# A change to a kernel

A Trainium2 kernel in raw Bass. Each change is traced through the code before it is run; then its result is given, and at the end why.

## The inputs

From the reference program:

~~~python
kernel_name = 'mk_adaln_d1_jaxref_r8_998096'
_drawn_inputs = setup_inputs
def setup_inputs(seed: int=0):
    np.random.seed(seed)
    _w = jnp.asarray
    def _L0_attn_setup():
        import jax, jax.numpy as jnp
        import numpy as np
        D_MODEL = 128
        NUM_HEADS = 16
        D_K = D_MODEL // NUM_HEADS
        ROPE_THETA = 10000.0
        def _apply_rope(t):
            S, dk = (t.shape[-2], t.shape[-1])
            inv_freq = 1.0 / ROPE_THETA ** (jnp.arange(0, dk, 2) / dk)
            angles = jnp.outer(jnp.arange(S), inv_freq)
            cos = jnp.repeat(jnp.cos(angles), 2, axis=-1).astype(t.dtype)
            sin = jnp.repeat(jnp.sin(angles), 2, axis=-1).astype(t.dtype)
            t_even = t[..., 0::2]
            t_odd = t[..., 1::2]
            t_rot = jnp.stack([-t_odd, t_even], axis=-1).reshape(t.shape)
            return t * cos + t_rot * sin
        key = jax.random.key(seed)
        kx, kq, kk, kv, ko = jax.random.split(key, 5)
        B, S = (4, 256)
        std = (2.0 / (D_MODEL + D_MODEL)) ** 0.5
        def w(k):
            return jax.random.truncated_normal(k, -3.0, 3.0, (D_MODEL, D_MODEL), jnp.float32) * std
        return {'x': jax.random.normal(kx, (B, S, D_MODEL), jnp.float32), 'Wq': w(kq), 'Wk': w(kk), 'Wv': w(kv), 'Wo': w(ko)}
    _L0_attn_in = _L0_attn_setup()
    def _L0_ffn_setup():
        import jax, jax.numpy as jnp
        import numpy as np
        import math
        N_EXP = 8
        TOP_K = 2
        CAPACITY_FACTOR = 1.25
        def _capacity(num_tokens):
            cap = math.floor(TOP_K * CAPACITY_FACTOR * num_tokens / N_EXP)
            cap += cap % 2
            return int(cap)
        key = jax.random.key(seed)
        k1, k2, k3, k4 = jax.random.split(key, 4)
        B, C, d = (4, 128, 128)
        x = jax.random.normal(k1, (B, C, d), dtype=jnp.float32)
        w_g = jax.random.normal(k2, (d, N_EXP), dtype=jnp.float32) * 0.02
        c_fc = jax.random.normal(k3, (N_EXP, d, 4 * d), dtype=jnp.float32) * 0.02
        c_proj = jax.random.normal(k4, (N_EXP, 4 * d, d), dtype=jnp.float32) * 0.02
        return {'x': x, 'w_g': w_g, 'c_fc': c_fc, 'c_proj': c_proj}
    _L0_ffn_in = _L0_ffn_setup()
    _L0_c = _w((lambda *s: np.random.randn(*s).astype(np.float32) * 0.05)(1, 128))
    _L0_wmod = _w((lambda *s: np.random.randn(*s).astype(np.float32) * 0.05)(128, 6 * 128) * 128 ** (-0.5))
    _d = {'L0_attn_x': _L0_attn_in['x'], 'L0_attn_Wq': _L0_attn_in['Wq'], 'L0_attn_Wk': _L0_attn_in['Wk'], 'L0_attn_Wv': _L0_attn_in['Wv'], 'L0_attn_Wo': _L0_attn_in['Wo'], 'L0_ffn_w_g': _L0_ffn_in['w_g'], 'L0_ffn_c_fc': _L0_ffn_in['c_fc'], 'L0_ffn_c_proj': _L0_ffn_in['c_proj'], 'L0_c': _L0_c, 'L0_wmod': _L0_wmod}
    _x0 = _d['L0_attn_x']
    _d['L0_attn_x'] = jax.random.normal(jax.random.fold_in(jax.random.key(seed), 1), (1, 2048, 128), dtype=_x0.dtype)
    del _x0
    return _d
def setup_inputs(seed=0):
    import zlib
    import numpy as np
    out = dict(_drawn_inputs(seed))
    spreads = {}
    factors = {'L0_attn_Wq': 2.929,
     'L0_attn_Wk': 2.835,
     'L0_ffn_w_g': 6.83,
     'L0_ffn_c_fc': 6.067,
     'L0_ffn_c_proj': 5.962}
    for name, (base, spread) in spreads.items():
        noise = np.random.default_rng([zlib.crc32(name.encode()), seed]).standard_normal(out[name].shape)
        drawn = base * np.exp(spread * noise) if base else spread * noise
        out[name] = jnp.asarray(drawn.astype(out[name].dtype))
    for name, factor in factors.items():
        out[name] = (out[name] * factor).astype(out[name].dtype)
    return out
~~~

## The kernel

This version passes the check below. Parts that the changes do not touch are left out, as marked.

~~~python
import numpy as np
import concourse.bass as bass
from concourse import mybir
from contextlib import ExitStack
P = 128
S = 2048
D = 128
H = 16
DK = D // H
NT = S // P
QB = 512
NB = S // QB
TB = QB // P
GH = 4
NG = H // GH
NU = NB * NG
NPAIR = H // 2
E = 8
TOPK = 2
F = 4 * D
NF = F // P
CAP = 2 * int(1.25 * S) // E
CT = CAP // P
NSLOT = E * CAP
ROW = D + 2
NOWHERE = 1e6
SCALE = float(DK) ** -0.5
EPS = 1e-5
TERMS = [(0, 0), (0, 1), (1, 0), (1, 1), (0, 2), (2, 0)]
ROWS = DK * len(TERMS)
KROWS = ROWS + 3
NW = 4
PR = 16
RINGLESS = ("ln", "score", "av", "evac", "maxend", "h2", "scatter")
def units():
    return [(b, g) for b in range(NB) for g in range(NG)]
def max_pieces(u):
    b, _ = units()[u]
    pieces = []
    for i in range(TB * b, TB * (b + 1)):
        pieces += [((j,), i, k0, QB) for k0 in range(0, QB * b, QB) for j in range(GH)]
        keys = P * (i + 1) - QB * b
        n = QB // keys
        pieces += [(tuple(range(j, min(j + n, GH))), i, QB * b, keys) for j in range(0, GH, n)]
    return pieces
def epilogue(b):
    return ([("norm", b, t) for t in range(TB)] + [("ot", b), ("wo", b), ("h2", b), ("h2t", b), ("logit", b), ("rank", b)]
            + [("scatter", b, n) for n in range(TOPK * TB)])
def projections(b):
    return [("q", b), ("qr", b), ("k", b), ("kr", b), ("v", b)]
EXPAND = {3: 2, 4: 3}
COST = {"mod": (400, "dve", 3000), "xt": (500, "act", 660), "q": (860, "dve", 610), "qr": (860, "dve", 4300),
        "k": (860, "dve", 610), "kr": (860, "dve", 1300), "v": (860, "act", 480), "negmax": (30, "act", 200),
        "norm": (430, "dve", 500), "ot": (430, "act", 480), "wo": (860, "dve", 2100), "h2": (0, "dve", 1100),
        "h2t": (430, "act", 660), "logit": (900, "dve", 1800), "rank": (220, "dve", 4500), "scatter": (0, None, 0),
        "ln": (0, "dve", 3000), "maxend": (0, "dve", 180), "evac": (0, "act", 480)}
SIGNAL = 250
AFTER = {"norm": 0, "ot": 100, "wo": 100, "h2": 1700, "h2t": 100, "logit": 100, "rank": 500, "scatter": 1500}
def make_plan():
    plan = [("ln", 0), ("xt", 0), ("mod", 0)] + projections(0)[:4] + [("ln", 1), ("xt", 1), ("v", 0), ("ln", 2), ("ln", 3)]
    clock = {"pe": 0.0, "dve": 0.0, "act": 0.0}
    released = [0.0] * NW
    exped = []
    later = []
    pieces = [(u, n) for u in range(NU) for n in range(len(max_pieces(u)))]
    tiles = [(u, kt, j) for u in range(NU) for kt in range(TB * (units()[u][0] + 1)) for j in range(GH)]
    rows_at = {0: 0.0}
    neg_at = {}
    avs = []
    evac_at = 0.0
    piece = tile = 0
    def at(time, step):
        later.append((time, len(later) + len(plan), step))
        later.sort()
    def then(steps, time):
        if steps:
            at(time, steps)
    def emit(step):
        kind = step[0]
        ring = kind not in RINGLESS
        if kind == "max":
            heads, i, k0, keys = max_pieces(step[1])[step[2]]
            ends = k0 + keys == P * (i + 1)
            pe = len(heads) * (keys / 2.4 + 3 + 56 * ends)
            who, cost = "dve", len(heads) * keys / 0.96 + 62
        elif kind == "score":
            pe, who, cost = (QB - first_column(step[1], step[2])) / 2.4 + 3, "act", 0
            cost = (QB - first_column(step[1], step[2])) / 1.2 + 55
        elif kind == "av":
            pe, who, cost = 2 * (QB - first_column(step[1], step[2])) / 2.4 + 66, None, 0
        else:
            pe, who, cost = COST[kind]
        start = clock["pe"]
        if ring:
            start = max(start, released[-NW] + SIGNAL)
        if kind == "score" and len(exped) >= 3:
            start = max(start, exped[-3] + SIGNAL)
        end = start + pe
        clock["pe"] = end
        over = end
        if who:
            over = clock[who] = max(clock[who], end + SIGNAL) + cost
        if ring:
            released.append(over)
        plan.append(step)
        return over
    def done(step, over):
        kind = step[0]
        if kind == "kr":
            b = step[1]
            rows_at[b] = over + 15500
        elif kind == "negmax":
            neg_at[step[1]] = over + 9500
    sequences = [(0, [("mod", 1)]), (2000, projections(1)[:4] + [("xt", 2), ("v", 1), ("xt", 3)]),
                 (45000, projections(2)), (70000, projections(3))]
    for time, steps in sequences:
        then(steps, time)
    scores_of = -1
    while piece < len(pieces) or tile < len(tiles) or avs:
        now = clock["pe"]
        held = lambda st: (st[0] == "negmax" and st[1] >= 2 and scores_of < st[1] - 2) or (
            st == ("norm", 0, 0) and ("v", NB - 1) not in plan) or (
            st[0] == "scatter" and scores_of < max(EXPAND) + 3)
        due = [x for x in later if x[0] <= now and not held(x[2][0])]
        if due:
            x = due[0]
            later.remove(x)
            steps = x[2]
            over = emit(steps[0])
            done(steps[0], over)
            if steps[1:]:
                nxt = steps[1]
                gap = AFTER.get(nxt[0], 500)
                then(steps[1:], (over if nxt[0] != "norm" else clock["pe"]) + gap)
            continue
        options = []
        if avs:
            u, kt, ready = avs[0]
            if kt == 0:
                ready = max(ready, evac_at)
            options.append((max(now, ready + SIGNAL), 0, "av"))
        if piece < len(pieces):
            u, n = pieces[piece]
            b = units()[u][0]
            ok = u <= max(scores_of, 0) + 2 and b in rows_at and (b < 2 or scores_of > NG * (b - 1) - 1 or
                                                                   tiles[tile][0] >= NG * (b - 1))
            if ok:
                options.append((max(now, rows_at[b], released[-NW] + SIGNAL), 1 if clock["dve"] <= clock["act"] + 500 else 3, "max"))
        if tile < len(tiles):
            u, kt, j = tiles[tile]
            room = not avs or tile - (GH * sum_kt(avs[0])) < PR
            if u in neg_at and room and not (len(avs) >= 4):
                options.append((max(now, neg_at[u], (exped[-3] if len(exped) >= 3 else 0) + SIGNAL), 2, "score"))
        waits = [x[0] for x in later if not held(x[2][0])]
        if waits and (not options or min(waits) < min(o[0] for o in options)):
            clock["pe"] = max(now + 1, min(waits))
            continue
        assert options, (plan[-5:], later)
        first = min(o[0] for o in options)
        what = min((o[1], o[2]) for o in options if o[0] <= first + 40)[1]
        if what == "av":
            u, kt, _ = avs.pop(0)
            emit(("av", u, kt))
            if kt == TB * (units()[u][0] + 1) - 1:
                evac_at = emit(("evac", u))
                b = units()[u][0]
                if u % NG == NG - 1 and b < NB - 1:
                    then(epilogue(b), evac_at)
        elif what == "max":
            u, n = pieces[piece]
            clock["pe"] = max(now, rows_at[units()[u][0]])
            emit(("max", u, n))
            piece += 1
            if piece == len(pieces) or pieces[piece][0] > u:
                over = emit(("maxend", u))
                at(over + 2500, [("negmax", u)])
        else:
            u, kt, j = tiles[tile]
            clock["pe"] = max(now, neg_at[u])
            exped.append(emit(("score", u, kt, j)))
            scores_of = u
            tile += 1
            if j == GH - 1:
                avs.append((u, kt, exped[-1] + 1200 + (1500 if kt >= TB * units()[u][0] else 0)))
    for x in later:
        plan += x[2]
    return plan + epilogue(NB - 1)
def sum_kt(av):
    u, kt, _ = av
    return sum(TB * (b + 1) for b, _ in units()[:u]) + kt
def first_column(u, kt):
    return P * max(0, kt - TB * units()[u][0])
class Steps:
    def __init__(self):
        self.plan = make_plan()
        self.ring = {s: n for n, s in enumerate(x for x in self.plan if x[0] not in RINGLESS)}
        self.tile = {}
        for s in self.plan:
            if s[0] == "score":
                self.tile[s[1:]] = len(self.tile)
        self.diag = {}
        for s in self.plan:
            if s[0] == "score" and s[2] >= TB * units()[s[1]][0]:
                self.diag[s[1:]] = len(self.diag) + 1
def block_kernel(nc, x, Wq, Wk, Wv, Wo, w_g, c_fc, c_proj, c, wmod, cos_t, sin_t, pad_t, out):
    f32, bf16, u32 = mybir.dt.float32, mybir.dt.bfloat16, mybir.dt.uint32
    ALU, ACT, AX = mybir.AluOpType, mybir.ActivationFunctionType, mybir.AxisListType
    st = Steps()
    plan, ring = st.plan, st.ring
    NRING = len(ring)
    q_rows = nc.dram_tensor("q_rows", (H, ROWS, S), bf16)
    k_rows = nc.dram_tensor("k_rows", (H, ROWS, S), bf16)
    m_rows = nc.dram_tensor("m_rows", (NU, 3 * TB * GH, P), bf16)
    slots_x = nc.dram_tensor("slots_x", (NSLOT, ROW), f32)
    parts_y = nc.dram_tensor("parts_y", (TOPK * S, D), f32)
    ctx = ExitStack()
    with ctx:
        def sb(name, shape, dt=f32):
            return ctx.enter_context(nc.sbuf_tensor(name, shape, dt))
        def sem(name):
            return ctx.enter_context(nc.semaphore(name))
        X = sb("X", [P, NT, D])
        XN = sb("XN", [P, NT, ROW])
        hT = sb("hT", [P, S])
        KS = sb("KS", [P, NPAIR, S], bf16)
        QP = sb("QP", [P, 2, NPAIR, 2, QB], bf16)
        VX = sb("VX", [P, NT, H, DK + 1])
        PRB = sb("PRB", [P, PR, QB])
        part_set = sb("part_set", [P, 2, 2, 3, QB], bf16)
        CS = sb("CS", [P, 2, S])
        W1 = CS[:, :, :].rearrange("p a s -> p (a s)").rearrange("p (e f) -> p e f", e=E)
        W2 = sb("W2", [P, E, NF, D])
        OT = sb("OT", [P, NG, QB])
        RT = sb("RT", [P, 2, 3, QB])
        wsb = sb("wsb", [P, 6, D])
        wg = sb("wg", [P, E])
        wm = PRB[:, 0:2, :].rearrange("p a b -> p (a b)")[:, 0:6 * D]
        MODB = sb("MODB", [P, 2, D])
        modT = sb("modT", [P, 4])
        ccol = sb("ccol", [P, 4])
        silu_b = sb("silu_b", [P, P])
        sign = sb("sign", [P, D])
        stats = sb("stats", [P, NT, 6])
        mv = sb("mv", [P, 2, NT, 2])
        veps = sb("veps", [P, NT])
        half = sb("half", [P, NT])
        rstd = sb("rstd", [P, 2, NT])
        ident = sb("ident", [P, P])
        identb = sb("identb", [P, P], bf16)
        causal = sb("causal", [P, P], bf16)
        before = sb("before", [P, P])
        ones = sb("ones", [P, P])
        mpart = sb("mpart", [P, 2, GH * TB, NB])
        mx = sb("mx", [P, 2, GH * TB])
        nm = sb("nm", [P, 2, 3, GH * TB])
        nmp = sb("nmp", [P, 2, 3, GH * TB], bf16)
        mrow = sb("mrow", [3 * GH * TB, 2, P], bf16)
        rl = sb("rl", [P, 2, H])
        LG = sb("LG", [P, TB, E])
        T8 = sb("T8", [P, TB, 8])
        I8 = sb("I8", [P, TB, 8], u32)
        io = sb("io", [P, E])
        idxf = sb("idxf", [P, TOPK, TB])
        OH = sb("OH", [P, E, TOPK, TB])
        incl = sb("incl", [P, E, TOPK, TB])
        restart = sb("restart", [P, E, TOPK, TB])
        count = sb("count", [P, E, TOPK])
        first = sb("first", [P, E, TB])
        OH_rank = sb("OH_rank", [P, E * TOPK * TB])
        rk = sb("rk", [P, TOPK, TB])
        taken = sb("taken", [P, TB])
        keep = sb("keep", [P, TOPK, TB])
        slotf = sb("slotf", [P, 3, TOPK, TB])
        put_at = sb("put_at", [P, 2, TOPK * TB], u32)
        back_to = sb("back_to", [P, E, CT], u32)
        row_id = sb("row_id", [P, TOPK, NT])
        row_u = sb("row_u", [P, TOPK, NT], u32)
        wt = sb("wt", [P, 3, TB])
        rt_flat = RT[:, :, :, :].rearrange("p a b n -> p (a b n)")
        empty = rt_flat[:, 0:CT * ROW].rearrange("p (t d) -> p t d", t=CT)
        XK = rt_flat[:, 4 * QB:4 * QB + TB * ROW].rearrange("p (t d) -> p t d", t=TB)
        On = rt_flat[:, 2 * QB:3 * QB].rearrange("p (t d) -> p t d", t=TB)
        OnT = rt_flat[:, 3 * QB:4 * QB]
        flat = KS[:, :, :].rearrange("p a s -> p (a s)").bitcast(f32)
        XB = flat[:, 0:2 * CT * ROW].rearrange("p (n t d) -> p n t d", n=2, t=CT)
        XBT = flat[:, 3 * CAP:5 * CAP].rearrange("p (n s) -> p n s", n=2)
        YB = flat[:, 5 * CAP:7 * CAP].rearrange("p (n t d) -> p n t d", n=2, t=CT)
        flatq = QP[:, :, :, :, :].rearrange("p c h a s -> p (c h a s)").bitcast(f32)
        HG = flatq[:, 0:2 * NF * CAP].rearrange("p (n f s) -> p n f s", n=2, f=NF)
        GY = PRB[:, :, :].rearrange("p a b -> p (a b)")[:, 0:TOPK * NT * D].rearrange("p (k t d) -> p k t d", k=TOPK, t=NT)
        WK = ctx.enter_context(nc.psum_tensor("work", [P, NW, QB], f32))
        SC = [ctx.enter_context(nc.psum_tensor(f"score{i}", [P, QB], f32)) for i in range(3)]
        AV = ctx.enter_context(nc.psum_tensor("av", [P, QB], f32))
        qp_zero = sem("qp_zero")
        w_in, mod_in, ones_in, w2_in, w1_in = (
            sem(n) for n in ("w_in", "mod_in", "ones_in", "w2_in", "w1_in"))
        x_in = [sem(f"x_in{b}") for b in range(NB)]
        rope_in = [sem(f"rope_in{b}") for b in range(NB)]
        wm_in, wqk_in = sem("wm_in"), sem("wqk_in")
        first_part, first_rest = sem("first_part"), sem("first_rest")
        wg_in, zero_out, parts_zero = sem("wg_in"), sem("zero_out"), sem("parts_zero")
        qk_put = [sem(f"qk_put{b}") for b in range(NB)]
        qk_got = [sem(f"qk_got{b}") for b in range(NB)]
        m_put, m_got = [sem(f"m_put{i}") for i in range(2)], [sem(f"m_got{i}") for i in range(2)]
        const_ok = sem("const_ok")
        pool_step = sem("pool_step")
        dve_step = sem("dve_step")
        dve_const = sem("dve_const")
        act_silu = sem("act_silu")
        silu_ok = sem("silu_ok")
        rot_ok = sem("rot_ok")
        stats_ok, rstd_ok, xn_ok = sem("stats_ok"), sem("rstd_ok"), sem("xn_ok")
        modt_ok, modb_ok = sem("modt_ok"), sem("modb_ok")
        full = [sem(f"full{i}") for i in range(NW)]
        free = [sem(f"free{i}") for i in range(NW)]
        ht_ok, vx_ok, roped, kparts_ok, qparts_ok = (
            sem(n) for n in ("ht_ok", "vx_ok", "roped", "kparts_ok", "qparts_ok"))
        mx_ok, nmp_ok, mrow_ok = sem("mx_ok"), sem("nmp_ok"), sem("mrow_ok")
        scored, exped, masked, av_ok, evaced = (
            sem(n) for n in ("scored", "exped", "masked", "av_ok", "evaced"))
        stats2_ok, h2_ok = sem("stats2_ok"), sem("h2_ok")
        wo_ok, w2_ok = sem("wo_ok"), sem("w2_ok")
        diff_ok, ediff_ok, oh_ok, rows_ok = (sem(n) for n in ("diff_ok", "ediff_ok", "oh_ok", "rows_ok"))
        scattered, xk_ok = sem("scattered"), sem("xk_ok")
        xb_in = [sem(f"xb_in{i}") for i in range(2)]
        xbt_ps, xbt_ok = sem("xbt_ps"), sem("xbt_ok")
        up_full, up_free = [sem(f"up_full{i}") for i in range(2)], [sem(f"up_free{i}") for i in range(2)]
        down_ps, yb_ok = sem("down_ps"), sem("yb_ok")
        last_ps, last_ok = sem("last_ps"), sem("last_ok")
        yb_out = [sem(f"yb_out{i}") for i in range(2)]
        parts_in = [sem(f"parts_in{b}") for b in range(NB)]
        out_ok, out_done = sem("out_ok"), sem("out_done")
        block = ctx.enter_context(nc.Block())
        def wait_full(eng, step):
            eng.wait_ge(full[ring[step] % NW], ring[step] // NW + 1)
            return WK[:, ring[step] % NW, :]
        def wait_read(eng, step):
            eng.wait_ge(free[ring[step] % NW], ring[step] // NW + 1)
        def last_bank(t):
            return (AV[:, 0:D], SC[2][:, 0:D], WK[:, 0, 0:D], WK[:, 1, 0:D], WK[:, 2, 0:D])[t]
        def parts(which, b, r):
            return part_set[:, which, b % 2, r, :]
        def release(eng, s):
            eng.sem_inc(free[ring[s] % NW], 1)
        q_pairs = q_rows.ap().rearrange("(a b) r s -> b r a s", b=2)
        k_pairs = k_rows.ap().rearrange("(a b) r s -> b r a s", b=2)
        @block.sync
        def _(sp):
            x_t = x[0].rearrange("(t p) d -> p t d", p=P)
            def load_block(b):
                sp.dma_start(X[:, TB * b:TB * (b + 1), :], x_t[:, TB * b:TB * (b + 1), :]).then_inc(x_in[b], 16)
                for n, table in enumerate((cos_t, sin_t)):
                    cols = slice(QB * b, QB * (b + 1))
                    sp.dma_start(CS[:, n, cols], table[:, cols]).then_inc(rope_in[b], 16)
                    if b == 0 and n == 0:
                        sp.dma_start(ccol[:, 0:1], c.rearrange("a p -> p a")).then_inc(mod_in, 16)
                        sp.dma_start(wm[:, :], wmod).then_inc(wm_in, 16)
                        for i, w in enumerate((Wq, Wk)):
                            sp.dma_start(wsb[:, i, :], w).then_inc(wqk_in, 16)
# ... lines 360 to 390 left out
            def put_negmax(u):
                b, g = units()[u]
                sp.wait_ge(mrow_ok, u + 1)
                sp.dma_start(m_rows[u], mrow[:, u % 2, :]).then_inc(m_put[u % 2], 16)
                sp.wait_ge(m_put[u % 2], 16 * (u // 2 + 1))
                src = m_rows[u].rearrange("(r a b i) q -> b r a (i q)", r=3, a=2, b=2)
                for par in range(2):
                    sp.dma_start(QP[64 * par + ROWS:64 * par + KROWS, par, 2 * g:2 * g + 2, b % 2, :],
                                 src[par]).then_inc(m_got[u % 2], 16)
# ... lines 400 to 402 left out
            def load_w2(n):
                two = slice(2 * n, 2 * n + 2)
                sp.dma_start(W2[:, two, :, :], c_proj[two].rearrange("e (f p) d -> p e f d", p=P)).then_inc(w2_in, 16)
            def load_w1(n):
                two = slice(2 * n, 2 * n + 2)
                sp.wait_ge(roped, 2 * NB)
                sp.dma_start(W1[:, two, :], c_fc[two].rearrange("e d f -> d e f")).then_inc(w1_in, 16)
            def fill_slots(e):
                sp.wait_ge(dve_const, 2)
                sp.dma_start(slots_x[e * CAP:(e + 1) * CAP, :].rearrange("(p t) d -> p t d", p=P),
                             empty).then_inc(zero_out, 16)
            def fill_parts(n):
                rows = slice(n * CT * P, min((n + 1) * CT, TOPK * NT) * P)
                dst = parts_y[rows, :].rearrange("(t p) d -> p t d", p=P)
                sp.dma_start(dst, empty[:, 0:min(CT, TOPK * NT - n * CT), 0:D]).then_inc(parts_zero, 16)
            loads = [(fill_slots, n) for n in range(E)] + [(load_w2, n) for n in range(E // 2)]
            loads += [(load_w1, n) for n in range(E // 2)] + [(fill_parts, n) for n in range(TOPK * NT // CT + 1)]
            for u in range(2, NU):
                put_negmax(u)
                if u in EXPAND:
                    expand(EXPAND[u])
                if u > max(EXPAND):
                    first = 4 * (u - max(EXPAND) - 1)
                    for load, n in loads[first:first + 4]:
                        load(n)
# ... lines 428 to 447 left out
        def _(pool):
            g = nc.gpsimd
            n = [0]
            def chain(ins):
                n[0] += 1
                ins.then_inc(pool_step, 1)
                pool.wait_ge(pool_step, n[0])
# ... lines 455 to 484 left out
            def rstd_of(which, tiles):
                chain(g.tensor_scalar(veps[:, tiles], mv[:, which, tiles, 1], EPS, None, ALU.add))
                g.tensor_tensor(rstd[:, which, tiles], veps[:, tiles], half[:, tiles], ALU.pow).then_inc(rstd_ok, 1)
            gates = 0
            for s in plan:
# ... lines 490 to 550 left out
                elif s[0] == "scatter":
# ... lines 552 to 557 left out
                    k, t = 1 - m // TB, m % TB
                    row = XN[:, TB * b + t, :] if k == 0 else XK[:, t, :]
                    g.indirect_dma_start(out=slots_x[:, :],
                                         out_offset=bass.IndirectOffsetOnAxis(
# ... lines 562 to 576 left out
        def _(act):
# ... lines 578 to 580 left out
            for s in plan:
                if s[0] == "xt":
# ... lines 583 to 585 left out
                    a.activation(hT[:, QB * b:QB * (b + 1)], w[:, 0:QB], ACT.Identity, bias=modT[:, 0:1],
                                 scale=modT[:, 1:2]).then_inc(free[ring[s] % NW], 1)
                elif s in (("qr", 0), ("kr", 0)):
                    i = s[0] == "kr"
# ... lines 590 to 596 left out
                elif s[0] == "v":
# ... lines 598 to 600 left out
                    a.activation(VX[:, TB * b:TB * (b + 1), :, 0:DK],
                                 w[:, 0:QB].rearrange("p (t h d) -> p t h d", t=TB, h=H),
                                 ACT.Copy).then_inc(free[ring[s] % NW], 1)
                elif s[0] == "negmax":
                    u = s[1]
# ... lines 606 to 608 left out
                    a.activation(mrow[:, u % 2, :], w[0:3 * GH * TB, 0:P // 2].bitcast(bf16),
                                 ACT.Copy).then_inc(free[ring[s] % NW], 1)
                    wait_read(act, s)
                    act.sem_inc(mrow_ok, 1)
# ... lines 613 to 638 left out
                elif s[0] == "ot":
                    w = wait_full(act, s)
                    if s[1] >= 1:
                        wait_full(act, ("wo", s[1] - 1))
                    a.activation(OnT, w, ACT.Copy).then_inc(free[ring[s] % NW], 1)
                elif s[0] == "h2t":
                    w = wait_full(act, s)
                    a.activation(hT[:, QB * s[1]:QB * (s[1] + 1)], w[:, 0:QB], ACT.Identity, bias=modT[:, 2:3],
                                 scale=modT[:, 3:4]).then_inc(free[ring[s] % NW], 1)
                elif s[0] == "rank":
                    act.wait_ge(diff_ok, s[1] + 1)
# ... lines 650 to 660 left out
        def _(dve):
            v = nc.vector
            n = [0]
            def chain(ins):
                n[0] += 1
                ins.then_inc(dve_step, 1)
                dve.wait_ge(dve_step, n[0])
            for s in plan:
# ... lines 669 to 697 left out
                elif kind == "mod":
# ... lines 699 to 707 left out
                    for i in range(2):
# ... lines 709 to 711 left out
                        chain(v.tensor_tensor(MODB[:, i, :], MODB[:, i, :], sign[:, :], ALU.mult))
                        chain(v.tensor_scalar(MODB[:, i, :], MODB[:, i, :], 0.25, None, ALU.max))
                        chain(v.tensor_tensor(MODB[:, i, :], MODB[:, i, :], sign[:, :], ALU.mult))
                    release(dve, s)
                    dve.sem_inc(modb_ok, 1)
                elif kind in ("q", "k"):
# ... lines 718 to 724 left out
                    v.tensor_tensor(RT[:, i, 0, :], w, CS[:, 0, QB * b:QB * (b + 1)],
                                    ALU.mult).then_inc(free[ring[s] % NW], 1)
                elif kind in ("qr", "kr"):
                    b, i = s[1], kind == "kr"
                    w = wait_full(dve, s)
                    v.tensor_tensor(RT[:, i, 1, :], w, CS[:, 1, QB * b:QB * (b + 1)],
                                    ALU.mult).then_inc(free[ring[s] % NW], 1)
                    wait_read(dve, s)
                    r, d1 = RT[:, i, 2, :], RT[:, i, 0, :]
# ... lines 734 to 753 left out
                elif s == ("v", NB - 1):
                    dve.wait_ge(kparts_ok, NB - 1)
                    chain(v.memset(empty, 0.0))
                    v.memset(empty[:, :, D:D + 1], NOWHERE).then_inc(dve_const, 1)
                elif kind == "max":
                    _, u, m = s
                    heads, i, k0, keys = max_pieces(u)[m]
                    w = wait_full(dve, s)
                    cols = slice(heads[0] * TB + i % TB, heads[-1] * TB + i % TB + 1, TB)
                    v.tensor_reduce(mpart[:, u % 2, cols, k0 // QB],
                                    w[:, 0:len(heads) * keys].rearrange("p (j k) -> p j k", k=keys),
                                    AX.X, ALU.max).then_inc(free[ring[s] % NW], 1)
                elif kind == "maxend":
                    u = s[1]
                    wait_read(dve, ("max", u, len(max_pieces(u)) - 1))
                    if u >= 2:
                        dve.wait_ge(nmp_ok, u - 1)
                    v.tensor_reduce(mx[:, u % 2, :], mpart[:, u % 2, :, 0:units()[u][0] + 1], AX.X,
                                    ALU.max).then_inc(mx_ok, 1)
                elif kind == "norm":
                    _, b, t = s
# ... lines 775 to 779 left out
                    v.tensor_tensor(On[:, t, :].rearrange("p (h d) -> p h d", h=H), strips[:, :, 0:DK],
                                    rl[:, t % 2, :].rearrange("p (h o) -> p h o", o=1).to_broadcast([P, H, DK]),
                                    ALU.mult).then_inc(free[ring[s] % NW], 1)
                elif kind == "wo":
                    b = s[1]
                    tiles = slice(TB * b, TB * (b + 1))
                    w = wait_full(dve, s)
                    v.tensor_tensor(X[:, tiles, :], w.rearrange("p (t d) -> p t d", t=TB), X[:, tiles, :],
                                    ALU.add).then_inc(free[ring[s] % NW], 1)
                    wait_read(dve, s)
                    for t in range(TB * b, TB * (b + 1)):
# ... lines 791 to 803 left out
                elif kind == "logit":
# ... lines 805 to 809 left out
                    for t in range(TB):
                        v.max(T8[:, t, :], LG[:, t, :]).then_inc(dve_step, 1)
                    n[0] += TB
                    dve.wait_ge(dve_step, n[0])
# ... lines 814 to 915 left out
        def _(pe):
            t_ = nc.tensor
            def take(step):
                r = ring[step]
                if r >= NW:
                    pe.wait_ge(free[r % NW], r // NW)
                return WK[:, r % NW, :], full[r % NW]
            pe.wait_ge(const_ok, 1)
            for s in plan:
                kind = s[0]
                if kind == "mod":
# ... lines 927 to 929 left out
                    if s[1] == 0:
                        for n, i in enumerate((0, 1, 3, 4)):
                            last = t_.matmul(w[:, n:n + 1], wm[:, i * D:(i + 1) * D], silu_b[:, 0:1],
                                             start=True, stop=True)
                    else:
                        for n, i in enumerate((2, 5)):
                            last = t_.matmul(w[:, n * D:(n + 1) * D], silu_b[:, :], wm[:, i * D:(i + 1) * D],
# ... lines 937 to 952 left out
                elif kind == "v":
# ... lines 954 to 959 left out
                    last.then_inc(ok, 1)
                elif kind == "max":
                    _, u, m = s
                    b, g = units()[u]
# ... lines 964 to 968 left out
                    if m == 0 and g == 0:
                        pe.wait_ge(qk_got[b], 16 * (4 if b < 2 else 6))
                    ends = k0 + keys == P * (i + 1)
                    for n, j in enumerate(heads):
# ... lines 973 to 1062 left out
            def turn(e):
                pe.wait_ge(xb_in[e % 2], 16 * (e // 2 + 1))
                if e == 0:
                    pe.wait_ge(exped, len(st.tile))
                else:
                    pe.wait_ge(xbt_ok, 2 * e)
                for t in range(CT):
                    dst = SC[0][:, t * P:(t + 1) * P] if t < 4 else SC[1][:, 0:P]
                    last = t_.transpose(dst, XB[:, e % 2, t, 0:D], ident[:, :])
                last.then_inc(xbt_ps, 1)
            for r in range(NRING - NW, NRING):
                pe.wait_ge(free[r % NW], r // NW + 1)
            pe.wait_ge(w1_in, 16 * E // 2)
            pe.wait_ge(w2_ok, E)
            pe.wait_ge(evaced, NU)
            turn(0)
            for e in range(E):
# ... lines 1080 to 1094 left out
                for t in range(CT):
                    dst = AV[:, t * D:(t + 1) * D] if t < 4 else SC[2][:, 0:D]
                    if e == E - 1:
                        dst = last_bank(t)
# ... lines 1099 to 1105 left out
_INS = ["L0_attn_x", "L0_attn_Wq", "L0_attn_Wk", "L0_attn_Wv", "L0_attn_Wo", "L0_ffn_w_g", "L0_ffn_c_fc",
        "L0_ffn_c_proj", "L0_c", "L0_wmod"]
def rotary_tables():
    inv = (1.0 / np.float32(10000.0) ** (np.arange(0, DK, 2, dtype=np.float32) / np.float32(DK))).astype(np.float32)
    ang = np.outer(np.arange(S, dtype=np.float32), inv).astype(np.float32)
    cos, sin = (np.repeat(f(ang).astype(np.float32), 2, axis=-1).T for f in (np.cos, np.sin))
    return np.ascontiguousarray(np.tile(cos, (H, 1))), np.ascontiguousarray(np.tile(sin, (H, 1)))
def kernel(**inputs):
# ... lines 1114 to 1125 left out
    for name, a in arrays.items():
        args.append(nc.dram_tensor(name, a.shape, _mybir.dt.from_np(a.dtype), kind="ExternalInput").ap())
    args.append(nc.dram_tensor("out_dram", (1, S, D), _mybir.dt.float32, kind="ExternalOutput").ap())
# ... lines 1129 to 1132 left out
~~~

## The check

Each version is built for the chip and then run in the instruction-level simulator with its race detector on. The run must end, and the outputs must be finite and agree with the reference within bounds. A version can fail by a data race, a semaphore race, a deadlock, NaN or inf, wrong values, a read of memory that it has not written, or a refusal by the build. The simulator fills memory that was never written with NaN and refuses most reads of bytes that still belong to an earlier tile.

## Change 1, to the kernel above

~~~diff
--- before.py
+++ after.py
@@ -112,7 +112,7 @@
         elif kind == "negmax":
             neg_at[step[1]] = over + 9500
     sequences = [(0, [("mod", 1)]), (2000, projections(1)[:4] + [("xt", 2), ("v", 1), ("xt", 3)]),
-                 (45000, projections(2)), (70000, projections(3))]
+                 (55000, projections(2)), (90000, projections(3))]
     for time, steps in sequences:
         then(steps, time)
     scores_of = -1
@@ -145,7 +145,7 @@
             ok = u <= max(scores_of, 0) + 2 and b in rows_at and (b < 2 or scores_of > NG * (b - 1) - 1 or
                                                                    tiles[tile][0] >= NG * (b - 1))
             if ok:
-                options.append((max(now, rows_at[b], released[-NW] + SIGNAL), 1 if clock["dve"] <= clock["act"] + 500 else 3, "max"))
+                options.append((max(now, rows_at[b], released[-NW] + SIGNAL), 1 if clock["dve"] <= clock["act"] + 1200 else 3, "max"))
         if tile < len(tiles):
             u, kt, j = tiles[tile]
             room = not avs or tile - (GH * sum_kt(avs[0])) < PR
~~~

### Trace

1. Hunk one, in `sequences`: the start times of `projections(2)` and `projections(3)` go from 45000/70000 to 55000/90000. Hunk two, in `make_plan`: the priority slack for "max" goes from `+ 500` to `+ 1200`. No instruction, buffer or wait changes by itself. What moves is the order of `plan`, hence the `ring` numbers, which every engine derives from one `Steps` object.

2. Ring numbers. `ring` enumerates the new plan; `take` waits `free[r % NW] >= r // NW`, and `wait_full` uses the same index. Step r=0 takes bank 0 with no wait, r=5 bank 1 after one release, and the tail loop covers the last four. Any order is consistent, since the engines walk the same list.

3. The SP queue has its own fixed order: `put_negmax(u)` for u=2.., with `EXPAND = {3: 2, 4: 3}`. So `expand(2)` precedes `put_negmax(4)` and `expand(3)` precedes `put_negmax(5)`. Question: can the later projections land after a score that needs those puts? PE would then wait on SP, and SP on a later PE step. The model clock decides.

4. Early clock. The initial plan ends with PE at 12270 and DVE at 22070. `mod 1` and `q 1` give DVE 25680; unit 0's 11 max pieces (6016 ns) interleave with qr/k of block 1. `maxend 0` falls at 36783, negmax 0 near 40118, so `neg_at[0]` is 50633. `kr 1` ends at 38678. Unit 1's maxend is near 44800, `neg_at[1]` about 57.7k; unit 2's maxend about 51.0k, `neg_at[2]` about 63.6k.

5. `projections(2)` at 55000: DVE is idle, q ends about 56.7k, qr 62.6k, k 65.5k, kr 68.8k, with unit 3's max pieces between (allowed once `scores_of` is 1, about 57.7k). `maxend 3` is near 70.8k, `neg_at[3]` near 83.4k. Unit 4 needs about 15.5 us of DVE, so maxend 4 is near 86.5k, negmax 4 near 89k and `neg_at[4]` near 99.2k. `kr 2` stands some 30k before the first `score 4`, so `expand(2)` cannot close a cycle.

6. `projections(3)` at 90000 shares DVE with unit 5's maxes: q about 92.4k, qr about 99.2k, k about 102k, kr about 105.7k, v on PE about 106.5k. Unit 5's DVE work then ends near 109 to 111k, negmax 5 about 113k, `neg_at[5]` about 123k. `kr 3` precedes `score 5` by well over 10k, so SP gets past `expand(3)` before anything needs `put_negmax(5)`.

7. After `put_negmax(5)` SP runs `fill_slots`, waiting `dve_const` 2. That increment sits in DVE's `("v", NB - 1)` branch, about 106k, ahead of `score 6`. `load_w1` waits `roped` 2*NB and comes at u=8 in `loads`. These waits close.

8. The `held` rule keeps `("norm", 0, 0)` out until `("v", 3)` is in the plan, protecting `On`, which aliases RT. The block 0 epilogue therefore moves from about 93k to about 107k. Does `evac 4` then come first? `OT` has NG slots and no block index, so evac 4 would overwrite slot 0 that norm 0 reads, or wait on a later PE step.

9. Unit 4 has 32 tiles: 20 full at 482 ns and shrinking ones, about 13.8k from 99.2k, so the last exp is near 113k. `avs` adds 2700, putting `evac 4` near 116k. The four norms follow v 3 with gap 0 from `clock["pe"]`, limited by ring slots, done by about 110k. The margin is roughly 6k; order holds, though it is the tightest place.

10. Scatters of block 0 wait for `scores_of >= 7`, as before; rank 0 is emitted long before unit 7. They are 1500 apart, 12k for eight, and unit 7's scores alone take 13.8k, so they precede `h2t 1`, which rewrites XK. Block 2's maxes need `rows_at[2]` (about 84k) and block 3's need about 121k; both precede use.

11. Hunk two only alters choices among options within 40 ns of the earliest. Max lead stays bounded by `u <= max(scores_of, 0) + 2`, which fits the `u % 2` buffers with the `nmp_ok` wait. The body of `expand` is left out and is not guessed at.

12. Weighing: no cycle or overtaken reader appears. The riskiest access is OT's reuse by `evac 4`, ordered by norm 0 being planned ahead of it. The forecast is a pass, with an estimated clock as the main doubt.

Verdict before the run: it passes the check (chance of passing: 77 in 100).

### Result

The version deadlocked.

~~~text
DeadlockException: Deadlock detected!
simulate(): machine quiescent with 7 timeline(s) still parked — deadlock:
  Core 0: DVE waits for PE, PE waits for SP, SP waits for PL, PL waits for DVE.
  Core 0: DVE is stuck at I-4040 (TensorReduce, kernel.py:763): full1 (Sem146) is 37 and must be >= 38. PE I-6319 (Matmult, kernel.py:975) would add 1, but comes 18 instructions after I-6292, where PE is stuck; 122 more instructions would add to it.
  Core 0: PE is stuck at I-6292 (EventSemaphore, just before kernel.py:997): m_got1 (Sem132) is 64 and must be >= 96. SP I-179 (DMACopy, kernel.py:398) would add 16, but comes 15 instructions after I-161, where SP is stuck; 11 more instructions would add to it.
  Core 0: SP is stuck at I-161 (DMACopy, kernel.py:380): kparts_ok (Sem156) is 2 and must be >= 3. PL I-645 (TensorScalarPtr, kernel.py:513) would add 1, but comes 12 instructions after I-623, where PL is stuck.
  Core 0: PL is stuck at I-623 (EventSemaphore, just before kernel.py:519): mx_ok (Sem158) is 6 and must be >= 7. DVE I-4055 (TensorReduce, kernel.py:771) would add 1, but comes 8 instructions after I-4040, where DVE is stuck; 9 more instructions would add to it.
  Core 0: ACT is stuck at I-1748 (Activation, kernel.py:622): scored (Sem161) is 96 and must be >= 97. PE I-6293 (Matmult, kernel.py:997) would add 1, but comes 1 instruction after I-6292, where PE is stuck; 543 more instructions would add to it.
~~~

## Trying a fix

PE's line has `m_got1` at 64 against 96: two gets of 16 for units 1 and 3, with unit 5 missing. SP stands before `put_negmax(5)`, likely in `expand(3)`, with `kparts_ok` at 2 against 3. PL, before `kr 3`, wants `mx_ok` 7, `maxend 6`, which DVE reaches only after maxes that PE issues behind `score 5`. So the plan has score 5, maxend 6, kr 3. Steps 4 and 6 missed it: the literal initial plan bypasses `emit`, so all clocks start at 0. `neg_at[5]` is then roughly 92k, and `projections(3)` from 90000 needs about 14k more. A repair must plan `kr` of each expanded block before scores behind its expansion. Restoring 70000 would leave `evac 4` close to block 0's norms, which wait for `v 3`; the planner should guard both orders.

~~~diff
--- before.py
+++ after.py
@@ -139,5 +139,7 @@
             if kt == 0:
                 ready = max(ready, evac_at)
-            options.append((max(now, ready + SIGNAL), 0, "av"))
+            b = units()[u][0]
+            if b == 0 or kt < TB * (b + 1) - 1 or ("norm", b - 1, TB - 1) in plan:
+                options.append((max(now, ready + SIGNAL), 0, "av"))
         if piece < len(pieces):
             u, n = pieces[piece]
@@ -150,5 +152,6 @@
             u, kt, j = tiles[tile]
             room = not avs or tile - (GH * sum_kt(avs[0])) < PR
-            if u in neg_at and room and not (len(avs) >= 4):
+            expanded = all(u <= v or ("kr", c) in plan for v, c in EXPAND.items())
+            if u in neg_at and room and expanded and not (len(avs) >= 4):
                 options.append((max(now, neg_at[u], (exped[-3] if len(exped) >= 3 else 0) + SIGNAL), 2, "score"))
         waits = [x[0] for x in later if not held(x[2][0])]
~~~

`score 5` can no longer precede `kr 3`, so PE reaches the maxes of unit 6, PL reaches `kr 3`, and SP passes on to `put_negmax(5)`. The last `av` of unit 4 also waits for norm 3 of block 0, which keeps `evac 4` behind block 0's norms in the plan. The planner still has `projections(3)` pending, so its assert holds. The remaining risk is a left-out wait that assumes `kr 3` before `maxend 6`, or a later epilogue that shifts; a pass is likelier. Chance of passing: 77 in 100.

The patched version passed the check.

The pass confirms that planning `kr` before the scores behind its expansion breaks the cycle; no chip run was made. The patch cures the fault, keeps both start times and the slack, and gives up score 5's place ahead of `kr 3`. The `av` guard was not tested alone, so its need is not proven. The body of `expand` is left out, but the message places SP in `expand(3)`: `scored` at 96 is the 64 tiles of units 0 to 3 and the 32 of unit 4, so PE is past unit 4, and in the printed loop only `expand(3)` stands between `put_negmax(4)` and `put_negmax(5)`. Deriving SP's order from the plan would be another place to mend.

## Why change 1 failed

A plan that all engines share is free of cycles only if no queue with its own order closes a chain of waits with it. SP always runs `expand(3)` between `put_negmax(4)` and `put_negmax(5)`, so `kr` 3 has to be planned before score 5. The rule comes from the code's semaphore waits and the message.

Before the change the start time 70000 kept that order by timing alone. The planner gated a score on `neg_at`, `room`, the length of `avs` and `exped`, and did not model SP's order.

A chip would hang too: the Trainium skill, in Debugging Trainium Hangs, names unsatisfiable waits as a usual cause.

The trace in hindsight. Step 3 asked the right question and step 6 closed it wrongly, on step 4's "The initial plan ends with PE at 12270 and DVE at 22070". The main loop in fact starts with `clock` at 0.0 and `rows_at = {0: 0.0}`, about 22k earlier on DVE than assumed. Unit 4's `neg_at` then falls near 70k, and `kr` 3 comes after score 5, not "well over 10k" before it.

Step 5's 30k margin for `kr` 2 is likewise likely only a few thousand, though the run got past it. Step 9's 6k margin for `evac 4` against `norm` 0 rests on the same clock and does not stand. The patched version guards that order, but no run shows whether a fault lay there.

Step 2's claim that any order is consistent holds for the ring numbers only, since SP keeps a separate order. Step 12's "no cycle" falls with step 6, and its claim that `norm` 0 is planned ahead of `evac` 4 rests on step 9's margin.

To carry over. When a change moves start times in a planner that also fixes queue order, first establish where its simulated clock starts and which steps advance it. Then compare the new plan order with any queue whose order does not follow the plan, here SP's `expand(3)` before `put_negmax(5)`.
